# A change to a kernel

A Trainium2 kernel in raw Bass. Each change is traced through the code before it is run; then its result is given, and at the end why.

## The inputs

From the reference program:

~~~python
kernel_name = 'mk_xattn_ffn_d1_seqx_r8_465f9f'
~~~

The reference program's inputs, by name, type and shape:

~~~text
x: float32 [32, 64, 512]
ctx_4096: float32 [32, 64, 512]
L0_xattn_Wq: float32 [512, 4096]
L0_xattn_bq: float32 [4096]
L0_xattn_Wkv: float32 [512, 2048]
L0_xattn_bkv: float32 [2048]
L0_xattn_Wo: float32 [4096, 512]
L0_xattn_bo: float32 [512]
L0_ffn_router_w: float32 [8, 512]
L0_ffn_router_b: float32 [8]
L0_ffn_A: float32 [8, 16, 512]
L0_ffn_Bm: float32 [8, 512, 16]
~~~

## The kernel

This version passes the check below. Parts that the changes do not touch are left out, as marked.

~~~python
from contextlib import ExitStack
from itertools import count
import concourse.bass as bass
import concourse.mybir as mybir
F32 = mybir.dt.float32
F32R = mybir.dt.float32r
ACT = mybir.ActivationFunctionType
ALU = mybir.AluOpType
AX = mybir.AxisListType.X
P = 128
B, L, D = 32, 64, 512
NH, NKV, HD = 32, 8, 128
G = NH // NKV
KC = D // P
# ... lines 15 to 19 left out
DUOS = UNITS // 2
# ... lines 21 to 23 left out
QR = 32
# ... lines 25 to 27 left out
CHUNKS = 2 * NKV // KVH // 2
PARTS = 2
PTILES = TILES // PARTS
STEPS = PARTS * CHUNKS
E, R = 8, 16
ER = E * R
FN = ER + E
# ... lines 35 to 39 left out
SKIP = -3.0e38
SLOTS = 3
LN_STEPS = 10
RING = 4
# ... lines 44 to 51 stand in the diff
USE_OF = {op: n for n, op in enumerate(OP_OF[k] for k in (1, 6, 2, 7, 4, 5, 3))}
BUF_OF = {0: 0, 1: 1, 2: 2, 3: 3, 5: 0, 4: 2, 6: 1}
# ... lines 54 to 60 stand in the diff
FIRST_HIGHS = [("c11", 0), ("c11", 1), ("c21", 0), ("c21", 1), ("c22", 0), ("c12", 0), ("c22", 1), ("c12", 1)]
FIRST_HIGH_AT = {name: n + 1 for n, name in enumerate(FIRST_HIGHS)}
FIRST_LOWS = [("c11", 0), ("c11", 1), ("c21", 0), ("c21", 1), ("c22", 0), ("c12", 0), ("c22", 1), ("c12", 1)]
FIRST_LOW_AT = {name: n + 1 for n, name in enumerate(FIRST_LOWS)}
PLACE = {"c11": (0, 0), "c12": (1, 0), "c21": (0, 2), "c22": (1, 2)}
COMBOS = {2: 2, 4: 1, 3: 3, 6: 4}
def parse(line):
    return [(w.rstrip("0123456789"), int(w.lstrip("abcdefghijklmnopqrstuvwxyzABCDEFGHIJKLMNOPQRSTUVWXYZ")))
            if w[-1].isdigit() else (w,) for w in line.split()]
# ... lines 70 to 80 left out
def start_order():
# ... lines 82 to 84 left out
    for j in range(STEPS):
        part, chunk = j // CHUNKS, j % CHUNKS
        for t in range(PTILES):
            order.append(("V", j, t))
# ... lines 89 to 96 left out
            if j == STEPS - 1:
                order.append(("x", early[t]))
        for b in range(PTILES // 4):
            for k in range(KVH):
                order.append(("K", j, b, k))
                if j == 0 and b == 1:
                    order.append(("x", late[k]))
                if b == 1 and chunk == CHUNKS - 1 and part + 1 < PARTS:
# ... lines 105 to 120 stand in the diff
    with ctx:
        def sb(name, shape, dt=F32):
            return ctx.enter_context(nc.sbuf_tensor(name, shape, dt))
        def sem(name):
# ... lines 125 to 157 left out
        kT = sb("kT", [P, UB, 2, L], F32R)
        v_raw = sb("v_raw", [P, PAIRS, HD])
        v_h, v_l = sb("v_h", [P, PAIRS, HD], F32R), sb("v_l", [P, PAIRS, HD], F32R)
        parts = sb("parts", [P, 7, D])
# ... lines 162 to 188 left out
        w_loaded, wo_loaded, k_loaded, v_loaded = sem("w_loaded"), sem("wo_loaded"), sem("k_loaded"), sem("v_loaded")
# ... lines 190 to 192 left out
        kv_stored = {t: sem(f"kv_stored{t}") for t in (0, 1, 2, 3, 4, 6)}
# ... lines 194 to 199 left out
        small_high, x_high, q_high, k_high = sem("small_high"), sem("x_high"), sem("q_high"), sem("k_high")
# ... lines 201 to 207 left out
        summed, y_added, combined, diff_step = sem("summed"), sem("y_added"), sem("combined"), sem("diff_step")
        s_added, s_turned, max_done, peak_done = sem("s_added"), sem("s_turned"), sem("max_done"), sem("peak_done")
        sum_done, total_done, inv_done, p_turned = sem("sum_done"), sem("total_done"), sem("inv_done"), sem("p_turned")
        o_low = sem("o_low")
# ... lines 212 to 241 left out
        kv_value, kv_free, stored = [], [], {}
        for m, name in enumerate(kv_order):
            kv_free.append(stored.get(kv_slot[m], 0))
            stored[kv_slot[m]] = kv_free[m] + (32 if name[0] == "V" else 16)
            kv_value.append(stored[kv_slot[m]])
# ... lines 247 to 270 left out
        def q_bias(c, r):
            return g_bias[:, PLACE[c][1] + r:PLACE[c][1] + r + 1]
        def w_block(row, col):
# ... lines 274 to 281 stand in the diff
            return isinstance(d, int) and d < DUOS
        def product_slot(d, p, k, r):
            return ((DUO_TASKS * p if opening_duo(d) else 0) + PROD_AT[k, r]) % RING
        def out_slot(d, p, j):
            return (DUO_TASKS * p + len(PROD) + j) % RING if opening_duo(d) else OUT_SLOTS[j]
        def value_bank(d, k, c, i):
            if d is not None and k == 0 and c == 0:
                return att[:, i, :]
            if d is not None and k == 1 and c == 1:
                return ring[:, PV_SLOTS[i], :]
            return turn[:, i, :]
        def high_at(d, c, r):
            return (FIRST_HIGH_AT if isinstance(d, int) and d == 0 else HIGH_AT)[c, r]
        def low_at(d, c, r):
# ... lines 296 to 302 stand in the diff
            return (w_block(0, 0), w_block(0, 1), s2, s3, s1, w_block(1, 1), s4)[op]
        EXPERT_BANKS = ((2, 3, 6), (7, 4, 2))
        def expert_place(t):
# ... lines 306 to 311 left out
        def _(sp):
# ... lines 313 to 324 left out
            def store_kv(name):
# ... lines 326 to 328 left out
                if name[0] == "V":
                    for i in range(2):
                        sp.dma_start(values_v[:, chunk * KVH:(chunk + 1) * KVH, 2 * (part * PTILES + name[2]) + i, :],
                                     parts[i * L:(i + 1) * L, kv_slot[m], :].rearrange("p (g d) -> p g d", d=HD)
                                     ).then_inc(kv_stored[kv_slot[m]], 16)
                else:
                    r0, c0 = (chunk * KVH + name[3]) * HD, (part * (PTILES // 4) + name[2]) * UTOK
                    sp.dma_start(keys_dram[r0:r0 + HD, c0:c0 + UTOK], parts[:, kv_slot[m], :]).then_inc(kv_stored[kv_slot[m]], 16)
# ... lines 337 to 367 left out
            for name in START:
                if name[0] in "KV":
# ... lines 370 to 375 left out
                    if name == ("K", STEPS - 1, 0, 0):
                        m = kv_no["K", 0, 0, 0]
                        sp.wait_ge(kv_stored[kv_slot[m]], kv_value[m])
# ... lines 379 to 399 left out
            def opening():
# ... lines 401 to 414 left out
                for t in kv_stored:
                    sp.wait_ge(kv_stored[t], stored[t])
# ... lines 417 to 425 left out
            def duo(g, p):
                d = g * DUOS + p
                last_group = isinstance(g, int) and g == NKV - 1
                last = last_group and p == DUOS - 1
                def product(k):
                    return d * len(PROD) + PROD_AT[k, 1] + 1
# ... lines 432 to 438 left out
                if p == 1 and last_group:
                    sp.wait_ge(wo_low, (STEPS + g) * KC + KC)
# ... lines 441 to 467 left out
        def _(pool):
# ... lines 469 to 473 left out
            for e in range(E):
                last = nc.gpsimd.memset(rev[:, e:e + 1], float(E - e))
            last.then_inc(const_ready, 1)
# ... lines 477 to 483 left out
            def split_wo(step, chunks):
                for c in chunks:
                    pool.wait_ge(wo_high, step * KC + c + 1)
                    low(wo_l[:, c, :], raw[:, c, :], wo_h[:, c, :]).then_inc(wo_low, 1)
            def split_q(g, ops, first):
                for op in ops:
                    pool.wait_ge(w_high, QLOWS + g * OPS + USE_OF[op] + 1)
                    low(w_l[:, op], w_source(op, first), w_h[:, op]).then_inc(w_low, 1)
            def query_low(d, c, r):
                pool.wait_ge(q_high, d * 8 + high_at(d, c, r))
                low(q_place(qT_l, c, r), slot_of(c, r).rearrange("p (b l) -> p b l", l=L),
                    q_place(qT_h, c, r)).then_inc(q_low, 1)
            def shift(u, c):
                blocks = slice(c * D // QR, (c + 1) * D // QR)
                pool.wait_ge(peak_done, u * 2 + c + 1)
                nc.gpsimd.tensor_tensor(s[:, blocks, :], s[:, blocks, :],
                                        row_max[:, blocks].unsqueeze(2).broadcast_to([P, D // QR, QR]),
                                        ALU.subtract).then_inc(shifted, 1)
            def normalise(u, c):
                blocks = slice(c * D // QR, (c + 1) * D // QR)
                pool.wait_ge(inv_done, u * 2 + c + 1)
                nc.gpsimd.tensor_tensor(s[:, blocks, :], s[:, blocks, :],
                                        row_sum[:, blocks].unsqueeze(2).broadcast_to([P, D // QR, QR]),
                                        ALU.mult).then_inc(probs_ready, 1)
            def probs_low(u, c):
                pool.wait_ge(p_high, u * 2 + c + 1)
                low(chunk_of(pT_l, c), sT[:, c * D:(c + 1) * D], chunk_of(pT_h, c)).then_inc(p_low, 1)
            def keys_low(u):
                pool.wait_ge(k_high, u + 1)
                low(kT[:, :, 1, :], k_raw[:], kT[:, :, 0, :]).then_inc(k_low, 1)
            def values_low(u):
                pool.wait_ge(v_high, u + 1)
                low(v_l[:], v_raw[:], v_h[:]).then_inc(v_low, 1)
# ... lines 517 to 528 left out
            def residual(t):
                pool.wait_ge(xn_ready, norm_no["x", t] + 1)
                nc.gpsimd.tensor_tensor(y[:, t, :], y[:, t, :], bo_bc, ALU.add).then_inc(resid_ready, 1)
            def opening():
                residual(3)
                residual(7)
                keys_low(0)
                query_low(0, "c11", 0)
                query_low(0, "c11", 1)
# ... lines 538 to 547 stand in the diff
                keys_low(1)
                shift(0, 1)
                normalise(0, 0)
                probs_low(0, 0)
                split_wo(STEPS, [2])
                query_low(1, "c11", 0)
                normalise(0, 1)
                query_low(1, "c11", 1)
                probs_low(0, 1)
                split_wo(STEPS, [3])
                shift(1, 0)
                keys_low(2)
                query_low(1, "c21", 0)
                query_low(1, "c21", 1)
                shift(1, 1)
                normalise(1, 0)
                values_low(1)
                probs_low(1, 0)
                query_low(1, "c22", 0)
                normalise(1, 1)
                query_low(1, "c12", 0)
                probs_low(1, 1)
                query_low(1, "c22", 1)
                query_low(1, "c12", 1)
                shift(2, 0)
                keys_low(3)
                shift(2, 1)
                split_q(1, [0], False)
                normalise(2, 0)
# ... lines 577 to 580 left out
                values_low(2)
                probs_low(2, 1)
                split_q(1, [3], False)
                split_q(1, [5], False)
                shift(3, 0)
                split_q(1, [4], False)
                split_q(1, [6], False)
            def duo(g, p):
                d = g * DUOS + p
                last_group = isinstance(g, int) and g == NKV - 1
                split = p == 1 and not last_group
                if p == 1:
                    split_wo(STEPS + g, [0, 1])
                keys_low(2 * d)
                shift(2 * d - 1, 1)
                query_low(d, "c11", 0)
                if p == 1:
                    split_wo(STEPS + g, [2])
                normalise(2 * d - 1, 0)
                if p == 1:
                    split_wo(STEPS + g, [3])
                query_low(d, "c11", 1)
                query_low(d, "c21", 0)
                values_low(2 * d - 1)
                query_low(d, "c21", 1)
                normalise(2 * d - 1, 1)
                probs_low(2 * d - 1, 0)
                probs_low(2 * d - 1, 1)
                query_low(d, "c22", 0)
# ... lines 610 to 623 stand in the diff
                probs_low(2 * d, 1)
                if split:
                    split_q(g + 1, [3], False)
                if p == 1 and last_group:
                    root("f", 0)
# ... lines 629 to 636 stand in the diff
            differences(1)
            pool.wait_ge(bc_loaded, 32)
            for t in (8, 12, 9, 13):
                residual(t)
            split_wo(1, range(KC))
# ... lines 642 to 646 left out
            split_wo(2, range(KC))
# ... lines 648 to 653 left out
            split_wo(3, range(KC))
# ... lines 655 to 661 left out
            split_q(0, list(USE_OF), True)
# ... lines 663 to 678 left out
        def _(act):
# ... lines 680 to 690 left out
            def split_wo(step, chunks):
                act.wait_ge(wo_loaded, step * 16 + 16)
                for c in chunks:
                    high(wo_h[:, c, :], raw[:, c, :]).then_inc(wo_high, 1)
            def split_q(g, ops, first):
                for op in ops:
                    if op in COMBOS:
                        act.wait_ge(combined, g * 4 + COMBOS[op])
                    else:
                        act.wait_ge(w_loaded, (STEPS + g) * 16)
                    high(w_h[:, op], w_source(op, first)).then_inc(w_high, 1)
# ... lines 702 to 731 left out
            def query_high(d, c, r):
                act.wait_ge(summed, d * len(SUMS) + SUM_AT[c, r])
                high(q_place(qT_h, c, r), slot_of(c, r).rearrange("p (b l) -> p b l", l=L)).then_inc(q_high, 1)
            def keys_high(u):
                act.wait_ge(k_loaded, u * 16 + 16)
                high(kT[:, :, 0, :], k_raw[:]).then_inc(k_high, 1)
            def probs_high(u, c):
                act.wait_ge(p_turned, u * 2 + c + 1)
                high(chunk_of(pT_h, c), sT[:, c * D:(c + 1) * D]).then_inc(p_high, 1)
            def values_high(u):
                act.wait_ge(v_loaded, u * 32 + 32)
                high(v_h[:], v_raw[:]).then_inc(v_high, 1)
            def output_high(u, c, i, d=None, k=None):
                act.wait_ge(o_filled, u * 4 + 2 * c + i + 1)
                if i == 0 and (not isinstance(u, int) or u > 0):
                    act.wait_ge(out_filled, u * UT - UT + 2 * c + 2)
                high(out_rows_of(oT_h, c, i),
                     value_bank(d, k, c, i).rearrange("p (n h l) -> p n h l", n=2, l=L)).then_inc(o_high, 1)
            def swap(dst, src, blocks):
                for q in (0, 2):
                    act.copy(dst[q * QR:(q + 1) * QR, blocks], src[(q + 1) * QR:(q + 2) * QR, blocks])
                    last = act.copy(dst[(q + 1) * QR:(q + 2) * QR, blocks], src[q * QR:(q + 1) * QR, blocks])
                return last
            def copy_half(u, c):
                act.wait_ge(scores_filled, u * 4 + 2 * c + 2)
                act.copy(half[L:P, c], att_s[L:P, :, 0, :])
                act.copy(half[0:L, c], att_s[0:L, :, 1, :]).then_inc(half_copied, 1)
            def swap_max(u, c):
                act.wait_ge(max_done, u * 2 + c + 1)
                swap(other, row_max, slice(c * D // QR, (c + 1) * D // QR)).then_inc(max_swapped, 1)
            def exponents(u, c):
                blocks = slice(c * D // QR, (c + 1) * D // QR)
                act.wait_ge(shifted, u * 2 + c + 1)
                nc.scalar.activation(s[:, blocks, :], s[:, blocks, :], ACT.Exp, scale=ATT_SCALE).then_inc(exp_done, 1)
            def swap_sum(u, c):
# ... lines 767 to 785 stand in the diff
                query_high(0, "c22", 1)
                copy_half(0, 1)
                swap_max(0, 0)
                query_high(0, "c12", 1)
                first_product(1, 1, 1)
                keys_high(1)
                exponents(0, 0)
                swap_max(0, 1)
                swap_sum(0, 0)
                exponents(0, 1)
                split_wo(STEPS, [2])
                query_high(1, "c11", 0)
                act.wait_ge(block_stored[6], 16 * DUOS)
                probs_high(0, 0)
                copy_half(1, 0)
                swap_sum(0, 1)
                query_high(1, "c11", 1)
                for op in (4, 5):
                    act.wait_ge(block_stored[op], 16 * DUOS)
                output_high(0, 0, 0)
                output_high(0, 0, 1)
                split_wo(STEPS, [3])
                swap_max(1, 0)
                probs_high(0, 1)
                copy_half(1, 1)
                keys_high(2)
                query_high(1, "c21", 0)
                query_high(1, "c21", 1)
# ... lines 814 to 853 left out
            def duo(g, p):
                d = g * DUOS + p
                last_group = isinstance(g, int) and g == NKV - 1
                split, last = p == 1 and not last_group, p == 1 and last_group
                def wo_high_part(c):
                    if p == 1:
                        if c == 0:
                            act.wait_ge(out_filled, 2 * d * UT - 2 * UT)
                        split_wo(STEPS + g, [c])
                wo_high_part(0)
                first_product(d, p, 0)
                keys_high(2 * d)
                first_product(d, p, 1)
                exponents(2 * d - 1, 0)
                wo_high_part(1)
                swap_max(2 * d - 1, 1)
                wo_high_part(2)
                output_high(2 * d - 2, 0, 0, d, 0)
                output_high(2 * d - 2, 0, 1, d, 0)
                query_high(d, "c11", 0)
                swap_sum(2 * d - 1, 0)
                wo_high_part(3)
                query_high(d, "c11", 1)
                exponents(2 * d - 1, 1)
                swap_sum(2 * d - 1, 1)
                output_high(2 * d - 2, 1, 0, d, 0)
                query_high(d, "c21", 0)
                output_high(2 * d - 2, 1, 1, d, 0)
                values_high(2 * d - 1)
# ... lines 883 to 912 stand in the diff
                if not last:
                    copy_half(2 * d + 1, 1)
                if not last:
                    swap_max(2 * d + 1, 0)
            for name in START:
                n = pos.get(name)
# ... lines 919 to 922 left out
                elif name[0] == "V" and name[2] == (2 if name[1] % 2 else 4):
                    if name[1] > 0:
                        act.wait_ge(ring_filled, pos["K", name[1] - 1, 1, KVH - 1] + 1)
                    split_wo(name[1], range(KC))
                elif name[0] == "K":
                    step, i = name[1], name[2] * KVH + name[3]
                    if i == 0:
                        act.wait_ge(ring_filled, n)
                        if step + 1 < STEPS:
                            split_wv(step + 1)
                        else:
                            act.wait_ge(wo_low, STEPS * KC)
                            act.dma_start(raw[:], wq_v[:, :, 0:D]).then_inc(w_loaded, 16)
                    if step in (1, STEPS - 1) and i < OPS:
                        act.wait_ge(ring_filled, n)
                        store_block(1 if step == 1 else 0, (0, 2, 1, 3, 6, 4, 5)[i], 4 if step == 1 else 8)
                    if step == STEPS - 1 and i == 3:
                        split_q(0, list(USE_OF), True)
# ... lines 941 to 982 left out
        def _(dve):
# ... lines 984 to 1006 left out
            def keys_or_values(name):
# ... lines 1008 to 1010 left out
                if kv_free[m] > 0:
                    dve.wait_ge(kv_stored[kv_slot[m]], kv_free[m])
# ... lines 1013 to 1022 left out
            def combine_w(g, what, first):
                s2, s1, s3, s4 = w_combos(first)
                if what == 1:
                    dve.wait_ge(w_loaded, (STEPS + g) * 16)
# ... lines 1027 to 1041 left out
            def ln_stats(kind, t0):
                for t in range(t0, t0 + 4):
                    tile_stats(kind, t)
                ln_combine(kind, t0)
            def tile_stats(kind, t):
                if kind == "f":
                    dve.wait_ge(y_added, (NU - UNITS) * UT + t + 1)
# ... lines 1049 to 1051 left out
            def ln_combine(kind, t0):
# ... lines 1053 to 1056 left out
                nc.vector.tensor_tensor(mean[:, four], mean_e, mean_o, ALU.add).then_inc(ln_step, 1)
                nc.vector.tensor_tensor(apart[:], mean_e, mean_o, ALU.subtract).then_inc(ln_step, 1)
                nc.vector.tensor_tensor(rstd[:, four], sq_e, sq_o, ALU.add).then_inc(ln_step, 1)
# ... lines 1060 to 1062 left out
                nc.vector.tensor_scalar(rstd[:, four], rstd[:, four], 1.0 / D, LN_EPS, ALU.mult,
                                        ALU.add).then_inc(ln_step, 1)
                dve.wait_ge(ln_step, done + 10)
                nc.vector.scalar_tensor_tensor(out=rstd[:, four], in0=apart[:], scalar=0.25, in1=rstd[:, four],
                                               op0=ALU.mult, op1=ALU.add).then_inc(var_ready, 1)
            def ln_tile(kind, t):
# ... lines 1069 to 1073 left out
                if kind == "f" and t < 2:
                    dve.wait_ge((k_low, wo_low)[t], (NU, (STEPS + NKV) * KC)[t])
# ... lines 1076 to 1081 left out
            def made(d, name, r):
                dve.wait_ge(summed, d * len(SUMS) + SUM_AT[name, r])
# ... lines 1084 to 1086 left out
            def y_sum(d, p, r):
                dve.wait_ge(copied, d * 2 + r + 1)
                slot_free(d, "c12", r)
                nc.vector.tensor_tensor(slot_of("y", r), product_of(d, p, 6, r), slot_of("x", r), ALU.add).then_inc(summed, 1)
            def z_sum(g, d, p, r):
                slot_free(d, "c22", r)
                if p == 0 and r == 1:
                    dve.wait_ge(w_low, QLOWS + g * OPS + OPS)
                made(d, "y", r)
                nc.vector.tensor_tensor(slot_of("z", r), product_of(d, p, 7, r), slot_of("y", r), ALU.add).then_inc(summed, 1)
            def w_sum(d, p, r):
                made(d, "z", r)
                nc.vector.tensor_tensor(slot_of("w", r), product_of(d, p, 5, r), slot_of("y", r), ALU.add).then_inc(summed, 1)
            def query_sum(d, p, c, r):
                k, what = {"c11": (2, "x"), "c21": (4, "z"), "c22": (5, "z"), "c12": (3, "w")}[c]
                if c == "c21" and r == 0:
                    slot_free(d, "c21", 0)
                elif c == "c21":
                    dve.wait_ge(q_low, d * 8 + low_at(d, "c11", 0))
                made(d, {"c11": "y", "c21": "z", "c22": "c21", "c12": "w"}[c], r)
                nc.vector.scalar_tensor_tensor(out=slot_of(c, r), in0=product_of(d, p, k, r), scalar=q_bias(c, r),
                                               in1=slot_of(what, r), op0=ALU.add, op1=ALU.add).then_inc(summed, 1)
            def s_add(u, c):
                cols = slice(c * D, (c + 1) * D)
                dve.wait_ge(half_copied, u * 2 + c + 1)
                if not isinstance(u, int) or u > 0:
                    dve.wait_ge(p_low, u * 2 - 1 + c)
                whole = sT[:, cols].rearrange("p (n q) -> p n q", n=2)
                nc.vector.tensor_tensor(whole[0:L], att_s[0:L, :, 0, :], half[L:P, c], ALU.add)
                nc.vector.tensor_tensor(whole[L:P], att_s[L:P, :, 1, :], half[0:L, c], ALU.add).then_inc(s_added, 1)
            def s_max(u, c):
                cols, blocks = slice(c * D, (c + 1) * D), slice(c * D // QR, (c + 1) * D // QR)
                dve.wait_ge(s_added, u * 2 + c + 1)
                nc.vector.transpose(low_or_x[:, cols], sT[:, cols]).then_inc(s_turned, 1)
                dve.wait_ge(s_turned, u * 2 + c + 1)
                nc.vector.tensor_reduce(row_max[:, blocks], s[:, blocks, :], AX, ALU.max).then_inc(max_done, 1)
            def s_peak(u, c):
                blocks = slice(c * D // QR, (c + 1) * D // QR)
                dve.wait_ge(max_swapped, u * 2 + c + 1)
                nc.vector.tensor_tensor(row_max[:, blocks], row_max[:, blocks], other[:, blocks],
                                        ALU.max).then_inc(peak_done, 1)
            def s_sum(u, c):
                blocks = slice(c * D // QR, (c + 1) * D // QR)
                dve.wait_ge(exp_done, u * 2 + c + 1)
                nc.vector.tensor_reduce(row_sum[:, blocks], s[:, blocks, :], AX, ALU.add).then_inc(sum_done, 1)
            def s_inverse(u, c):
                blocks = slice(c * D // QR, (c + 1) * D // QR)
                dve.wait_ge(sum_swapped, u * 2 + c + 1)
                nc.vector.tensor_tensor(row_sum[:, blocks], row_sum[:, blocks], other[:, blocks],
                                        ALU.add).then_inc(total_done, 1)
                dve.wait_ge(total_done, u * 2 + c + 1)
                nc.vector.reciprocal(row_sum[:, blocks], row_sum[:, blocks]).then_inc(inv_done, 1)
            def p_turn(u, c):
                cols = slice(c * D, (c + 1) * D)
                dve.wait_ge(probs_ready, u * 2 + c + 1)
                nc.vector.transpose(sT[:, cols], low_or_x[:, cols]).then_inc(p_turned, 1)
            def add_out(u, T, i, slot):
                t = T * UT + i
                dve.wait_ge(out_filled, u * UT + i + 1)
                nc.vector.tensor_tensor(y[:, t, :], ring[:, slot, :], y[:, t, :], ALU.add).then_inc(y_added, 1)
            def output_low(u, c, i, d=None, k=None):
                dve.wait_ge(o_high, u * 4 + 2 * c + i + 1)
                low(out_rows_of(oT_l, c, i), value_bank(d, k, c, i).rearrange("p (n h l) -> p n h l", n=2, l=L),
                    out_rows_of(oT_h, c, i)).then_inc(o_low, 1)
            def opening():
                nc.vector.tensor_copy(g_bias[:], bias[:, 0:G]).then_inc(bias_ready, 1)
# ... lines 1153 to 1166 stand in the diff
                query_sum(0, 0, "c22", 0)
                w_sum(0, 0, 1)
                query_sum(0, 0, "c22", 1)
                query_sum(0, 0, "c12", 0)
                s_add(0, 0)
                query_sum(0, 0, "c12", 1)
                s_max(0, 0)
                s_add(0, 1)
                s_peak(0, 0)
                s_max(0, 1)
                y_sum(1, 1, 0)
                s_sum(0, 0)
                s_peak(0, 1)
                y_sum(1, 1, 1)
                s_inverse(0, 0)
                query_sum(1, 1, "c11", 0)
                query_sum(1, 1, "c11", 1)
                p_turn(0, 0)
                z_sum(0, 1, 1, 0)
                s_sum(0, 1)
                z_sum(0, 1, 1, 1)
                query_sum(1, 1, "c21", 0)
                s_add(1, 0)
                s_inverse(0, 1)
                s_max(1, 0)
                p_turn(0, 1)
                output_low(0, 0, 0)
                query_sum(1, 1, "c21", 1)
# ... lines 1195 to 1245 left out
            def duo(g, p):
                d = g * DUOS + p
                last_group = isinstance(g, int) and g == NKV - 1
                split, last = p == 1 and not last_group, p == 1 and last_group
                def add(j):
                    add_out(2 * d - 2 + j // UT, (2 * p + 2) % UNITS + j // UT, j % UT, out_slot(d, p, j))
# ... lines 1252 to 1254 left out
                s_peak(2 * d - 1, 0)
                y_sum(d, p, 0)
                s_max(2 * d - 1, 1)
                y_sum(d, p, 1)
                s_sum(2 * d - 1, 0)
                s_peak(2 * d - 1, 1)
                query_sum(d, p, "c11", 0)
                query_sum(d, p, "c11", 1)
                output_low(2 * d - 2, 0, 0, d, 0)
                output_low(2 * d - 2, 0, 1, d, 0)
                s_inverse(2 * d - 1, 0)
                z_sum(g, d, p, 0)
                z_sum(g, d, p, 1)
                s_sum(2 * d - 1, 1)
                query_sum(d, p, "c21", 0)
                query_sum(d, p, "c21", 1)
                p_turn(2 * d - 1, 0)
                w_sum(d, p, 0)
                query_sum(d, p, "c22", 0)
                w_sum(d, p, 1)
# ... lines 1275 to 1322 stand in the diff
                ins.then_inc(router_step, 1)
                dve.wait_ge(router_step, next(steps))
            def over(v):
# ... lines 1326 to 1332 left out
            def router_choice(batch):
                dve.wait_ge(experts_filled, (batch + 1) * ETILES)
                for bank, ts in expert_banks(batch):
                    n = ts.stop - ts.start
                    last = nc.vector.tensor_tensor(lg[:, ts, :], expert_mem[:, bank, 0:n, ER:FN],
                                                   rb_bc[:].unsqueeze(1).broadcast_to([P, n, E]), ALU.add)
                chain(last)
                first_max(lg, m1, sel1)
                chain(nc.vector.scalar_tensor_tensor(out=lg2, in0=sel1, scalar=SKIP, in1=lg, op0=ALU.mult, op1=ALU.add))
                first_max(lg2, m2, sel2)
                nc.vector.tensor_tensor(diff, m2, m1, ALU.subtract).then_inc(gate_diff, 1)
            def router_gates(batch):
                dve.wait_ge(gate_exp, batch + 1)
                chain(nc.vector.tensor_scalar(top, diff, 1.0, 1.0 / LORA_SCALE, ALU.add, ALU.mult))
# ... lines 1347 to 1393 left out
            for name in VECTOR_TAIL:
                kind, n = name[0], pos.get(name)
                if kind == "O":
# ... lines 1397 to 1399 left out
                    nc.vector.tensor_tensor(y[:, t, :], ring[:, tail_slot[name], :], y[:, t, :], ALU.add).then_inc(y_added, 1)
                elif kind == "e":
                    dve.wait_ge(ring_filled, n + 1)
                    nc.vector.tensor_tensor(y[:, name[1], :], ring[:, tail_slot[name], :], y[:, name[1], :],
                                            ALU.add).then_inc(ring_emptied, 1)
# ... lines 1405 to 1445 left out
        def _(pe):
# ... lines 1447 to 1454 left out
            def wait_tail_slot(name):
                n = ring_tail.index(name)
                if n < 2:
                    pe.wait_ge(y_added, (NU - 3) * UT + n + 1)
                else:
                    if ring_tail[n - 2][0] == "O":
                        j = ring_tail[n - 2][1]
                        pe.wait_ge(y_added, (NU - 2) * UT + j + 1)
                    else:
                        pe.wait_ge(ring_emptied, emptied_at[ring_tail[n - 2]])
            def turn_columns(dst, src, width=P):
                rows = src.shape[0]
                for c in range(KC):
                    last = nc.tensor.transpose(dst[:, c * width:(c + 1) * width], src[:, c * P:(c + 1) * P],
# ... lines 1469 to 1483 left out
            def values(name):
# ... lines 1485 to 1490 left out
                for c in range(KC):
# ... lines 1492 to 1495 left out
                    last = passes(ring[:, start_slot(n), :], (tokens_h[:, c], tokens_l[:, c]), (wv_h[:, c, :], wv_l[:, c, :]),
                                  c == 0, c == KC - 1)
                last.then_inc(ring_filled, 1)
            def keys(name):
# ... lines 1500 to 1502 left out
                for c in range(KC):
                    if b == 0 and k == 0:
                        pe.wait_ge(wo_low, step * KC + c + 1)
                    last = passes(ring[:, start_slot(n), :], (wo_h[:, c, cols], wo_l[:, c, cols]),
                                  (cT[b][0][:, c, :], cT[b][1][:, c, :]), c == 0, c == KC - 1)
                last.then_inc(ring_filled, 1)
# ... lines 1509 to 1511 left out
            def product(g, p, k, r):
                d, op, n = g * DUOS + p, OP_OF[k], PROD_AT[k, r]
                first, second = isinstance(d, int) and d == 0, isinstance(d, int) and d == 1
                buf = op if first else BUF_OF[op]
                if r == 0:
                    if not first:
                        pe.wait_ge(block_loaded[buf], d * 32 if op >= XBUFS else d * 16 if op == 3 else d * 32 - 16)
                    if p == 0:
                        pe.wait_ge(w_low, QLOWS + g * OPS + USE_OF[op] + 1)
# ... lines 1521 to 1526 stand in the diff
                    pe.wait_ge(ring_emptied, FIRST_UNIT - RING + 1 + n)
                elif second:
                    pe.wait_ge(summed, SUM_AT["c22" if k == 1 else "c12", r])
                else:
                    pe.wait_ge(y_added, d * 8 - 16 + UT + n + 1)
                rows, slot = slice(r * HD, (r + 1) * HD), product_slot(d, p, k, r)
                for c in range(2):
                    last = passes(ring[:, slot, :], (w_h[:, op, c, rows], w_l[:, op, c, rows]),
                                  (xo[:, buf, 0, c, :], xo[:, buf, 1, c, :]), c == 0, c == 1)
                last.then_inc(prod_filled, 1)
            def out_project(u, slot, i):
                pe.wait_ge(o_low, u * 4 + 2 + i // 2 * 2)
                tok = slice(i * P, (i + 1) * P)
                for h in range(G):
                    last = passes(ring[:, slot, :], (oT_h[:, h, tok], oT_l[:, h, tok]),
                                  (wo_h[:, h, :], wo_l[:, h, :]), h == 0, h == G - 1)
                last.then_inc(out_filled, 1)
            def scores(d, k, c):
                u = 2 * d + k
                pe.wait_ge(q_low, d * 8 + max(low_at(d, name, r) for name in (("c12", "c22") if k else ("c11", "c21")) for r in range(2)))
                pe.wait_ge(k_low, u + 1)
                if not isinstance(u, int) or u > 0 or c > 0:
                    pe.wait_ge(s_added, u * 2 + c)
                if k == 0 and c == 0 and not opening_duo(d):
                    pe.wait_ge(o_low, (2 * d - 2) * 4 + 2)
                for b in range(4 * c, 4 * c + 4):
                    dst = att_s[:, b // 2 % 2, b % 2, :]
                    q_h, q_l = (q[:, k, b].rearrange("p h l -> p (h l)") for q in (qT_h, qT_l))
                    mm(dst, kT[:, b].rearrange("p i l -> p (i l)"), q_h, start=True, stop=False)
                    last = mm(dst, kT[:, b].rearrange("p i l -> p (i l)"), q_l, start=False, stop=True)
                    if b % 2:
                        last.then_inc(scores_filled, 1)
            def outputs(u, c, d=None, k=None):
                pe.wait_ge(v_low, u + 1)
                pe.wait_ge(p_low, u * 2 + c + 1)
# ... lines 1562 to 1569 stand in the diff
                    pe.wait_ge(o_low, u * 4 + 2 * c)
                else:
                    pe.wait_ge(tile_emptied, tile_no["x", 7] + 1)
                for n in range(2 * c, 2 * c + 2):
                    for v, p in ((v_h, pT_h), (v_l, pT_h), (v_h, pT_l)):
                        for i in range(2):
                            keys_of = slice(i * L, (i + 1) * L)
                            last = mm(value_bank(d, k, c, i)[:, n % 2 * G * L:(n % 2 + 1) * G * L], v[keys_of, n, :], p[keys_of, n, :],
                                      start=p is pT_h and v is v_h, stop=p is pT_l)
# ... lines 1579 to 1592 stand in the diff
                product(0, 0, 1, 1)
                product(0, 0, 6, 0)
                product(0, 0, 6, 1)
                product(0, 0, 2, 0)
# ... lines 1597 to 1604 left out
                scores(0, 0, 0)
                product(0, 0, 3, 1)
                product(0, 1, 1, 0)
                scores(0, 0, 1)
# ... lines 1609 to 1615 left out
                scores(0, 1, 0)
# ... lines 1617 to 1625 left out
                pe.wait_ge(wo_low, STEPS * KC + KC)
# ... lines 1627 to 1631 left out
                scores(1, 0, 1)
# ... lines 1633 to 1636 left out
                scores(1, 1, 0)
                out(1, 1, 6)
                out(1, 1, 7)
                scores(1, 1, 1)
            def duo(g, p):
# ... lines 1642 to 1655 left out
                product(g, p, 5, 1)
                product(g, p, 3, 0)
                if p == 1:
# ... lines 1659 to 1671 stand in the diff
                out(d, p, 6)
                out(d, p, 7)
                scores(d, 1, 1)
            def down(t):
                batch = t // ETILES
                bank, place = expert_place(t)
                if t in (0, 3):
                    pe.wait_ge(y_added, (NU - 3) * UT + bank + 1)
                elif t in (6, 8):
                    pe.wait_ge(o_low, NU * 4)
# ... lines 1682 to 1689 left out
                for c in range(KC):
                    last = passes(expert_mem[:, bank, place, :], (f_h[:, c, :], f_l[:, c, :]),
                                  (fw_h[:, c, :], fw_l[:, c, :]), c == 0, c == KC - 1)
                last.then_inc(experts_filled, 1)
            def turn_products(batch):
                for c in range(2):
# ... lines 1696 to 1698 left out
                    for t in range(4 * c, 4 * c + 4):
                        last = nc.tensor.transpose(ring[:, tail_slot[name], (t % 4) * P:(t % 4 + 1) * P], hw[:, t, :], ident[:])
                    last.then_inc(ring_filled, 1)
# ... lines 1702 to 1780 left out
~~~

## The check

Each version is built for the chip and then run in the instruction-level simulator with its race detector on. The run must end, and the outputs must be finite and agree with the reference within bounds. A version can fail by a data race, a semaphore race, a deadlock, NaN or inf, wrong values, a read of memory that it has not written, or a refusal by the build. The simulator fills memory that was never written with NaN and refuses most reads of bytes that still belong to an earlier tile.

## Change 1, to the kernel above

~~~diff
--- before.py
+++ after.py
@@ -44,8 +44,8 @@
 XBUFS = 4
 OPS = 7
 DUO_TASKS = 2 * OPS + 2 * UT
-OUT_SLOTS = (2, 3, 2, 3, 0, 1, 2, 3)
-PV_SLOTS = (0, 1)
+OUT_SLOTS = (2, 3, 1, 0, 0, 1, 2, 3)
+PV_SLOTS = (2, 3)
 PROD = [(k, r) for k in (1, 6, 2, 7, 4, 5, 3) for r in range(2)]
 PROD_AT = {name: n for n, name in enumerate(PROD)}
 OP_OF = {1: 0, 2: 1, 6: 2, 7: 3, 5: 4, 4: 5, 3: 6}
@@ -54,7 +54,7 @@
 SUMS = [("y", 0), ("y", 1), ("c11", 0), ("c11", 1), ("z", 0), ("z", 1), ("c21", 0), ("c21", 1), ("w", 0), ("c22", 0),
         ("w", 1), ("c22", 1), ("c12", 0), ("c12", 1)]
 SUM_AT = {name: n + 1 for n, name in enumerate(SUMS)}
-HIGHS = [("c11", 0), ("c11", 1), ("c21", 0), ("c21", 1), ("c22", 0), ("c12", 0), ("c12", 1), ("c22", 1)]
+HIGHS = [("c11", 0), ("c11", 1), ("c21", 0), ("c21", 1), ("c22", 0), ("c12", 0), ("c22", 1), ("c12", 1)]
 HIGH_AT = {name: n + 1 for n, name in enumerate(HIGHS)}
 LOWS = [("c11", 0), ("c11", 1), ("c21", 0), ("c21", 1), ("c22", 0), ("c12", 0), ("c22", 1), ("c12", 1)]
 LOW_AT = {name: n + 1 for n, name in enumerate(LOWS)}
@@ -105,16 +105,17 @@
                     order.append(("c", (part + 1) * PTILES + k))
     return order
 def start_vector_order(order):
-    after = {("V", 0, 3): [("S", 8)], ("V", 0, 5): [("S", 12)], ("V", 0, 6): [("n", 8), ("n", 12)],
+    after = {("V", 0, 7): [("S", 8)], ("K", 0, 0, 0): [("S", 12)], ("K", 0, 0, 2): [("n", 8), ("n", 12)],
              ("V", 1, 3): [("n", 10), ("n", 14)],
              ("V", 2, 5): [("S", 0)], ("K", 2, 0, 0): [("S", 4)], ("K", 2, 1, 3): [("n", 0), ("n", 4)]}
+    before = {}
     runs = ([8, 12, 9, 13], [10, 14, 11, 15], [0, 4, 1, 5, 2, 6, 3, 7])
     for run in runs:
         for a, b in zip(run, run[2:]):
-            after["x", a] = [("n", b)]
+            before["x", a] = [("n", b)]
     steps = []
     for name in order:
-        steps += [name] + after.get(name, [])
+        steps += before.get(name, []) + [name] + after.get(name, [])
     return steps
 def build(nc, x, ctx_in, wq, bq, wkv, bkv, wo, bo, router_w, router_b, A, Bm, out, keys_dram, values_dram):
     ctx = ExitStack()
@@ -274,8 +275,9 @@
             return raw[:, 2 * col:2 * col + 2, row * HALF:(row + 1) * HALF]
         def slot_of(name, r):
             if name == "c21":
-                return parts[:, 6 if r == 0 else 0, :]
-            return parts[:, {"x": 0, "c11": 0, "y": 2, "w": 2, "c12": 2, "z": 4, "c22": 4}[name] + r, :]
+                return parts[:, 4 if r == 0 else 5, :]
+            return parts[:, {"x": (5, 6), "c11": (5, 6), "y": (2, 0), "w": (2, 0), "c12": (2, 0), "z": (1, 3),
+                             "c22": (1, 3)}[name][r], :]
         def start_slot(n):
             return (n - FIRST_UNIT) % RING
         def opening_duo(d):
@@ -296,7 +298,7 @@
             return (FIRST_LOW_AT if isinstance(d, int) and d == 0 else LOW_AT)[c, r]
         def w_combos(first):
             memory = (low_or_x[:, 0:D], low_or_x[:, D:2 * D], sT[:, 0:D], sT[:, D:2 * D]) if first else (
-                parts[:, 3, :], parts[:, 6, :], parts[:, 4, :], parts[:, 5, :])
+                parts[:, 0, :], parts[:, 4, :], parts[:, 1, :], parts[:, 3, :])
             return [m.rearrange("p (k n) -> p k n", k=2) for m in memory]
         def w_source(op, first):
             s2, s1, s3, s4 = w_combos(first)
@@ -538,10 +540,10 @@
                 query_low(0, "c21", 0)
                 query_low(0, "c21", 1)
                 split_wo(STEPS, [0])
+                query_low(0, "c22", 0)
                 values_low(0)
-                query_low(0, "c22", 0)
+                query_low(0, "c12", 0)
                 split_wo(STEPS, [1])
-                query_low(0, "c12", 0)
                 query_low(0, "c22", 1)
                 shift(0, 0)
                 query_low(0, "c12", 1)
@@ -610,14 +612,14 @@
                 query_low(d, "c12", 0)
                 query_low(d, "c22", 1)
                 shift(2 * d, 0)
-                query_low(d, "c12", 1)
-                keys_low(2 * d + 1)
-                shift(2 * d, 1)
-                normalise(2 * d, 0)
                 if split:
                     split_q(g + 1, [0], False)
+                normalise(2 * d, 0)
+                keys_low(2 * d + 1)
+                query_low(d, "c12", 1)
+                probs_low(2 * d, 0)
                 values_low(2 * d)
-                probs_low(2 * d, 0)
+                shift(2 * d, 1)
                 normalise(2 * d, 1)
                 if split:
                     split_q(g + 1, [2, 1], False)
@@ -629,8 +631,8 @@
                 shift(2 * d + 1, 0)
                 if split:
                     split_q(g + 1, [5, 4, 6], False)
+            split_wo(0, range(KC))
             root("x", 8)
-            split_wo(0, range(KC))
             root("x", 12)
             split_wv(1)
             differences(0)
@@ -767,19 +769,18 @@
                 act.wait_ge(sum_done, u * 2 + c + 1)
                 swap(other, row_sum, slice(c * D // QR, (c + 1) * D // QR)).then_inc(sum_swapped, 1)
             def opening():
-                act.wait_ge(kv_stored[0], stored[0])
                 first_product(0, 0, 0)
-                act.wait_ge(kv_stored[1], stored[1])
+                act.wait_ge(kv_stored[6], stored[6])
                 first_product(0, 0, 1)
                 keys_high(0)
                 query_high(0, "c11", 0)
                 query_high(0, "c11", 1)
-                split_wo(STEPS, [0])
-                values_high(0)
                 query_high(0, "c21", 0)
                 query_high(0, "c21", 1)
+                split_wo(STEPS, [0])
                 query_high(0, "c22", 0)
                 copy_half(0, 0)
+                values_high(0)
                 split_wo(STEPS, [1])
                 query_high(0, "c12", 0)
                 first_product(1, 1, 0)
@@ -883,30 +884,30 @@
                 query_high(d, "c21", 1)
                 query_high(d, "c22", 0)
                 probs_high(2 * d - 1, 0)
+                query_high(d, "c12", 0)
+                query_high(d, "c22", 1)
+                probs_high(2 * d - 1, 1)
                 copy_half(2 * d, 0)
                 if split:
                     split_q(g + 1, [0], False)
-                probs_high(2 * d - 1, 1)
-                query_high(d, "c12", 0)
-                query_high(d, "c12", 1)
-                copy_half(2 * d, 1)
                 swap_max(2 * d, 0)
-                query_high(d, "c22", 1)
+                exponents(2 * d, 0)
+                swap_sum(2 * d, 0)
                 output_high(2 * d - 1, 0, 0, d, 1)
                 output_high(2 * d - 1, 0, 1, d, 1)
                 output_high(2 * d - 1, 1, 0, d, 1)
-                swap_max(2 * d, 1)
-                exponents(2 * d, 0)
                 output_high(2 * d - 1, 1, 1, d, 1)
                 keys_high(2 * d + 1)
-                swap_sum(2 * d, 0)
+                copy_half(2 * d, 1)
+                query_high(d, "c12", 1)
+                probs_high(2 * d, 0)
+                values_high(2 * d)
+                swap_max(2 * d, 1)
                 exponents(2 * d, 1)
+                copy_half(2 * d + 1, 0)
                 if split:
                     split_q(g + 1, [2], False)
-                values_high(2 * d)
                 swap_sum(2 * d, 1)
-                probs_high(2 * d, 0)
-                copy_half(2 * d + 1, 0)
                 if split:
                     split_q(g + 1, [1, 3, 5, 4, 6], False)
                 probs_high(2 * d, 1)
@@ -1153,14 +1154,15 @@
                 dve.wait_ge(bias_ready, 1)
                 dve.wait_ge(kv_stored[2], stored[2])
                 y_sum(0, 0, 0)
-                dve.wait_ge(kv_stored[3], stored[3])
+                dve.wait_ge(kv_stored[0], stored[0])
                 y_sum(0, 0, 1)
                 query_sum(0, 0, "c11", 0)
                 query_sum(0, 0, "c11", 1)
+                dve.wait_ge(kv_stored[1], stored[1])
+                z_sum(0, 0, 0, 0)
+                dve.wait_ge(kv_stored[3], stored[3])
+                z_sum(0, 0, 0, 1)
                 dve.wait_ge(kv_stored[4], stored[4])
-                z_sum(0, 0, 0, 0)
-                z_sum(0, 0, 0, 1)
-                dve.wait_ge(kv_stored[6], stored[6])
                 query_sum(0, 0, "c21", 0)
                 query_sum(0, 0, "c21", 1)
                 w_sum(0, 0, 0)
@@ -1275,48 +1277,49 @@
                 output_low(2 * d - 2, 1, 0, d, 0)
                 query_sum(d, p, "c22", 1)
                 s_inverse(2 * d - 1, 1)
-                add(0)
                 output_low(2 * d - 2, 1, 1, d, 0)
                 p_turn(2 * d - 1, 1)
                 query_sum(d, p, "c12", 0)
+                add(0)
                 s_add(2 * d, 0)
-                query_sum(d, p, "c12", 1)
                 s_max(2 * d, 0)
                 add(1)
-                s_add(2 * d, 1)
                 s_peak(2 * d, 0)
-                s_max(2 * d, 1)
+                add(2)
+                s_sum(2 * d, 0)
+                add(3)
                 output_low(2 * d - 1, 0, 0, d, 1)
                 output_low(2 * d - 1, 0, 1, d, 1)
+                s_inverse(2 * d, 0)
                 output_low(2 * d - 1, 1, 0, d, 1)
-                s_peak(2 * d, 1)
-                s_sum(2 * d, 0)
+                query_sum(d, p, "c12", 1)
                 output_low(2 * d - 1, 1, 1, d, 1)
-                add(2)
+                s_add(2 * d, 1)
+                p_turn(2 * d, 0)
+                s_max(2 * d, 1)
+                add(4)
                 if split:
                     combine_w(g + 1, 1, False)
-                add(3)
+                s_peak(2 * d, 1)
+                add(5)
                 if split:
                     combine_w(g + 1, 2, False)
-                s_inverse(2 * d, 0)
+                if last:
+                    ln_stats("f", 0)
+                s_add(2 * d + 1, 0)
                 s_sum(2 * d, 1)
-                p_turn(2 * d, 0)
                 if split:
                     combine_w(g + 1, 3, False)
-                add(4)
-                add(5)
-                if last:
-                    ln_stats("f", 0)
+                if not last:
+                    add(6)
                 s_inverse(2 * d, 1)
+                if not last:
+                    s_max(2 * d + 1, 0)
                 if split:
                     combine_w(g + 1, 4, False)
-                s_add(2 * d + 1, 0)
                 p_turn(2 * d, 1)
                 if not last:
-                    add(6)
-                    s_max(2 * d + 1, 0)
                     add(7)
-                if not last:
                     s_add(2 * d + 1, 1)
             steps = count(1)
             def chain(ins):
@@ -1521,6 +1524,8 @@
                 before = {6: None, 1: None, 2: "x", 7: "y", 4: "c11", 5: "z", 3: "c21"}[k]
                 if before == "x":
                     pe.wait_ge(copied, d * 2 + r + 1)
+                elif (k, r) == (3, 1) and not opening_duo(d):
+                    pe.wait_ge(y_added, d * 8 - 8 + 3)
                 elif before is not None:
                     pe.wait_ge(summed, d * len(SUMS) + SUM_AT[before, r])
                 elif first:
@@ -1562,8 +1567,7 @@
                 if d is not None and k == 0 and c == 0:
                     pe.wait_ge(s_added, u * 2 + 4)
                 elif d is not None and k == 1 and c == 1:
-                    for r in range(2):
-                        pe.wait_ge(summed, d * len(SUMS) + SUM_AT["c12", r])
+                    pe.wait_ge(y_added, d * 8 - 8 + 2)
                 elif d is not None:
                     pe.wait_ge(o_low, u * 4)
                 elif not isinstance(u, int) or u > 0 or c > 0:
@@ -1579,14 +1583,17 @@
                             if n % 2 and p is pT_l:
                                 last.then_inc(o_filled, 1)
             def out(d, p, j):
-                if j < 2 or j < 4 and opening_duo(d):
+                if opening_duo(d) and j < 4:
                     pe.wait_ge(summed, d * len(SUMS) + SUM_AT[("c22", "c12")[j // 2], j % 2])
                 elif opening_duo(d):
                     pe.wait_ge(y_added, d * 8 - 8 + j - 4 + 1)
-                elif j in (4, 5):
-                    pe.wait_ge(o_low, (2 * d - 1) * 4 + 3 + j - 4)
+                elif j in (0, 1, 2, 3, 5):
+                    name, r = {0: ("c22", 0), 1: ("c22", 1), 2: ("c21", 1), 3: ("c12", 0), 5: ("c12", 1)}[j]
+                    pe.wait_ge(summed, d * len(SUMS) + SUM_AT[name, r])
+                elif j == 4:
+                    pe.wait_ge(y_added, d * 8 - 8 + 4)
                 else:
-                    pe.wait_ge(y_added, d * 8 - 8 + (j - 2 if j < 4 else j - 4) + 1)
+                    pe.wait_ge(o_low, (2 * d - 1) * 4 + 3 + j - 6)
                 out_project(2 * d - 2 + j // UT, out_slot(d, p, j), j % UT)
             def opening():
                 product(0, 0, 1, 0)
@@ -1659,13 +1666,13 @@
                     pe.wait_ge(wo_low, (STEPS + g) * KC + KC)
                 out(d, p, 0)
                 scores(d, 0, 0)
-                product(g, p, 3, 1)
                 out(d, p, 1)
-                scores(d, 0, 1)
+                out(d, p, 2)
+                out(d, p, 3)
                 outputs(2 * d - 1, 0, d, 1)
                 outputs(2 * d - 1, 1, d, 1)
-                out(d, p, 2)
-                out(d, p, 3)
+                product(g, p, 3, 1)
+                scores(d, 0, 1)
                 out(d, p, 4)
                 out(d, p, 5)
                 scores(d, 1, 0)
~~~

### Trace

1. Hunks in order.
- `OUT_SLOTS` becomes (2,3,1,0,0,1,2,3) and `PV_SLOTS` (2,3): PSUM ring banks.
- `HIGHS`: c22,1 becomes 7th and c12,1 8th on `q_high`.
- `start_vector_order`: "S" and "n" steps move; "n" goes before "x".
- `slot_of`, `w_combos`: new slots of `parts`.
- Pool opening, duo and start: `values_low`, `query_low`, `keys_low`, `shift`, `split_q` and `split_wo(0)` move.
- ACT opening: waits `kv_stored[6]` instead of [0] and [1]; wo and v splits move.
- ACT duo: `copy_half(2d,1)`, `query_high`, `exponents` and `keys_high` are reordered.
- DVE opening: `kv_stored` waits follow the new slots.
- DVE duo: adds, lows, s-steps and combines are reordered.
- PE: new waits for product (3,1), `outputs` k=1 c=1 and `out`; the duo issue order changes.

2. Ring banks, steady duo. Product slots are n%4: (4,0),(4,1) in 0,1; (5,0),(5,1) in 2,3; (3,0),(3,1) in 0,1. PE order is product 3,0 (0), out0 (2), out1 (3), out2 (1), out3 (0), PV (2,3), product 3,1 (1), out4 (0), out5 (1), out6 (2), out7 (3). Is each bank emptied first?
- out0, out1 wait on `summed` for c22,0 and c22,1, the last readers of banks 2 and 3.
- out2 waits on c21,1, the reader of (4,1). out3 waits on c12,0, the reader of (3,0).
- PV waits `y_added` d*8-8+2, which is add(0) and add(1).
- Product 3,1 waits +3 (add(2)) and out4 waits +4 (add(3)). out5 waits on c12,1.
- out6 and out7 wait `o_low` (2d-1)*4+3 and +4, the lows of PV banks 2 and 3.
The next duo's n=0..3 wait for (d-1)*8-8+5..8, which are adds 4..7. Every reuse has a reader's increment behind it.

3. Opening duo slots. For d=1, product (3,0) has n=12 and slot (22+12)%4=2; out2 has slot (22+14+2)%4=0+2=2 and waits on c12,0. The `opening_duo` branch keeps the waits for j<4 and j>=4, and the new (3,1) branch excludes it. Closed.

4. The `parts` renaming. x and c11 are in 5,6; y, w and c12 in 2,0; z and c22 in 1,3; c21 in 4,5. c21 r=1 shares slot 5 with c11 r=0, and `dve.wait_ge(q_low, d * 8 + low_at(d, "c11", 0))` orders that. The combos take 0,4,1,3, formerly y1, c21_0, z0, z1 as 3,6,4,5: the same roles. The start waits follow: x needs slot 6, y slots 2 and 0, z slots 1 and 3, c21 slot 4. `kv_stored` has no slot 5. Any other start user of slot 5 would be in omitted lines.

5. `HIGHS`. In the new ACT duo the order is c11,0, c11,1, c21,0, c21,1, c22,0, c12,0, c22,1, c12,1, which agrees with the table. `high_at` uses this table for d=1 too, whose last ACT calls are in omitted lines 814-853. That order cannot be settled here.

6. oT buffers. `output_high(2d-1,0,0)` waits `out_filled` (2d-1)*4-4+2 = 8d-6, so out0 and out1 are done. `output_high(2d-1,1,0)` waits 8d-4, so out2 and out3 are done. PE issues all four before `outputs(2d-1,...)`, and PE matmuls complete in program order, as the PSUM page of the Trainium skill states. No deadlock appears here.

7. Weights at p=1. `split_q(g+1,[...,6])` rewrites `w_h[:,6]`, which product 3,1 reads, and that product is now later. Op 6 waits `combined` for what=4; DVE reaches that combine after `query_sum(c12,1)`, which consumes the product. Closed.

8. Can the DVE, PE and ACT chain stop? `s_add(2d,0)` needs `copy_half(2d,0)`, which needs scores(d,0,0). ACT first passes c12,0, c22,1 and `probs_high(2d-1,1)`, whose DVE producers precede that s_add. PV needs add(1); add(1) needs out1 and s_max. Product 3,1 needs add(2), which needs out2, already issued. c12,1 follows `output_low(2d-1,1,0)`, which ACT serves without c12,1. No cycle appears in the printed lines.

9. Keys. The buffer is `kT = sb("kT", [P, UB, 2, L], F32R)`: its UB index is a batch inside one unit, with no unit index. `scores(d,0,c)` reads `kT[:, b]` for b in range(4c,4c+4), so c=0 takes 0..3 and c=1 takes 4..7. `keys_high(u)` is `act.wait_ge(k_loaded, u * 16 + 16)` and then a write of `kT[:, :, 0, :]`, all eight. What holds `keys_high(2d+1)` back until `scores(d,0,1)` has read 4..7?

10. In the old duo ACT issued `copy_half(2d,1)` before `keys_high(2d+1)`. That copy waits `scores_filled` u*4+2c+2 = 8d+4 for u=2d, c=1, which is the last pair of scores(d,0,1). The opening follows the same form: `copy_half(0,1)` before `keys_high(1)`, `copy_half(1,1)` before `keys_high(2)`.

11. In the new duo ACT issues `copy_half(2d,0)` (`scores_filled` 8d+2), swaps, exponents, four `output_high(2d-1,...)`, `keys_high(2d+1)`, and only then `copy_half(2d,1)`. With d=2, u=4: `keys_high(5)` follows a wait for `scores_filled` 18, while scores(2,0,1) ends at 20. Do the output waits cover it? The last, `output_high(3,1,1)`, waits `o_filled` 3*4+2+1+1=16, produced by `outputs(3,1,...)`. PE issues that before `product(g,p,3,1)` and `scores(2,0,1)`, so it proves nothing about the later scores.

12. Does another path order them? Scores(2,0,1) waits product 3,1's `y_added` 8+3=11 through PE order, and `s_added` 9. Nothing makes ACT wait for 20. `k_loaded` 96 could order it only if SP's load of unit 5 came behind a wait that proves scores(2,0,1) complete; those SP lines are left out. SP fills `k_raw`, whose readers are `keys_high` and `keys_low`, so its own hazard needs only `k_low`. Pool's `keys_low(2d+1)` waits only `k_high` and rewrites `kT[:, :, 1, :]` just as early; its preceding `normalise(2d,0)` depends on c=0 only. Engines run independently, as the overview page of the Trainium skill says, so the write and the PE read of batches 4..7 are unordered.

13. Other ACT moves. `values_high(2d)` and `probs_high(2d,0)` follow `output_high(2d-1,1,1)`, hence after outputs(2d-1) read v and pT. `exponents(2d,0)` and `swap_sum(2d,0)` follow the DVE peak and sum. These close.

14. Weighing. Ring banks, slots and the printed counters hold. The fault on every steady duo is `keys_high(2d+1)` and `keys_low(2d+1)` overwriting `kT` with no completed-read wait on `scores(d,0,1)`. The race detector would report it before any comparison of values. The doubts are the omitted SP key-load waits, and the d=1 `q_high` order would also fail as a race. The forecast is a data race.

Verdict before the run: it fails with a data race (chance of passing: 14 in 100).

### Result

The version failed with a data race.

~~~text
RaceCondition: Single-core race (core 0)
WRITE(kT) without proper synchronization with prior op READ(kT) which is PE instruction #1473, but this WRITE is only synchronized with PE instructions through #1465.
Prior Instruction I-6293 :  PE Matmult out=[dt.float32@banks_set+2048:[[4096, 128], [1, 256]]] in=[dt.float32r@qT_l_set+1024:[[4096, 128], [1, 256]], dt.float32r@kT_set+512:[[1024, 128], [1, 128]]] start_tensor_calc=False stop_tensor_calc=True tile_size=(128, 128) tile_position=(0, 0) 
Current Instruction I-1860 : ACT Activation wait:S[k_loaded]>=R[Activation_tmp_1857] out=[dt.float32r@kT_set:[[1024, 128], [128, 8], [1, 64]]] in=[dt.float32@k_raw_set:[[512, 128], [1, 512]], 0, 1, 0] func=ActivationFunctionType.Copy  update:S[k_high]++1
~~~

## Trying a fix

Steps 9 to 12 found this fault. PE #1473 is the `kT` read, likely in `scores(d,0,1)`; I-1860 is `keys_high(2d+1)`, synchronized only through #1465, likely the last of `outputs(2d-1,1)`. `copy_half(2d,1)` placed first supplies the missing wait; `keys_low(2d+1)` inherits it through `k_high`.

~~~diff
--- before.py
+++ after.py
@@ -898,6 +898,6 @@
                 output_high(2 * d - 1, 1, 0, d, 1)
                 output_high(2 * d - 1, 1, 1, d, 1)
+                copy_half(2 * d, 1)
                 keys_high(2 * d + 1)
-                copy_half(2 * d, 1)
                 query_high(d, "c12", 1)
                 probs_high(2 * d, 0)
~~~

ACT now waits for `scores_filled` 8d+4, the last pair of `scores(d,0,1)`, before it rewrites `kT`. That score needs `add(2)`, the earlier outputs and unit 2d's keys, none of which needs `keys_high(2d+1)`, so no cycle appears in the printed lines. No count changes. The remaining risk is a later race or a blocked wait in left-out lines, such as the SP loads or the weight combines, which the first race may have hidden. Chance of passing: 80 in 100.

The patched version passed the check.

The run confirms that no race remains in the simulator; the patched version was not run on a chip. The patch cures the fault: ACT passes the 8d+4 wait before it rewrites `kT`. It takes back one pair of the change's new order; the overlap of `keys_high(2d+1)` with `scores(d,0,1)` that it ends was the fault itself. A bare `scores_filled` wait before `keys_high` was another place. The message bears out the match to `scores(d,0,1)`: `kT_set+512` in rows of 1024 elements is batch 4, the first that c=1 reads, and the patch adds a wait only up to the end of `scores(d,0,1)`. The match of #1465 rests on the left-out body of `passes`.

## Why change 1 failed

The rule that decides the case is in the code. `kT` has no unit index, so the keys of the next unit may overwrite it only after the current unit's last scores have read it.

Before the change, the wait inside `copy_half(2 * d, 1)` proved that read complete, because the copy stood ahead of the key write on the ACT queue. The `o_filled` waits of `output_high(2 * d - 1, ...)` proved it too, because PE issued `scores(d, 0, 1)` before `outputs(2 * d - 1, ...)`. The change took away both: ACT moved the copy behind the key write, and PE moved the scores behind the outputs.

A chip is exposed too: the overview page of the Trainium skill says that engines synchronize only through semaphores, so keys of the next unit could enter these scores (not run).

The trace in hindsight. The forecast was right, and steps 9 to 11 decided it and hold. Step 14's "the d=1 `q_high` order would also fail as a race" rested on left-out ACT lines; the patched version keeps those lines and the new `HIGHS` and passes, so the check shows no such fault. Step 12's open doubt, whether SP's key load waits for the scores, is settled by the message: the write was ordered with PE only up to a point before that read. Step 4's doubt about other users of slot 5 is answered by the same pass.

To carry over. When a reordering moves a write that reuses a buffer, such as `keys_high`, the waits ahead of it on its queue, or the last reader of the old contents, go through the waits that the writer still passes first and check that at least one of them proves that read complete in the reader's new place on its own queue.
